# A change to a kernel

A Trainium2 kernel in raw Bass. Each change is traced through the code before it is run; then its result is given, and at the end why.

## The inputs

From the reference program:

~~~python
kernel_name = 'mk_seq_postln_d1_jaxref_r4_9dc92a'
_drawn_inputs = setup_inputs
def setup_inputs(seed: int=0):
    np.random.seed(seed)
    _w = jnp.asarray
    def _L0_attn_setup():
        import jax, jax.numpy as jnp
        import numpy as np
        D_MODEL = 256
        D_STATE = 64
        EXPAND = 2
        D_INNER = D_MODEL * EXPAND
        DT_RANK = 32
        B, L = (4, 1024)
        key = jax.random.key(seed)
        ks = jax.random.split(key, 8)
        s = lambda fan_in: 1.0 / np.sqrt(fan_in)
        return {'x': jax.random.normal(ks[0], (B, L, D_MODEL), dtype=jnp.float32), 'W_in': jax.random.uniform(ks[1], (2 * D_INNER, D_MODEL), minval=-s(D_MODEL), maxval=s(D_MODEL)), 'conv_w': jax.random.uniform(ks[2], (D_INNER, 1, 4), minval=-s(4), maxval=s(4)), 'conv_b': jax.random.uniform(ks[3], (D_INNER,), minval=-s(4), maxval=s(4)), 'W_x': jax.random.uniform(ks[4], (DT_RANK + 2 * D_STATE, D_INNER), minval=-s(D_INNER), maxval=s(D_INNER)), 'W_dt': jax.random.uniform(ks[5], (D_INNER, DT_RANK), minval=-s(DT_RANK), maxval=s(DT_RANK)), 'b_dt': jax.random.uniform(ks[6], (D_INNER,), minval=-s(DT_RANK), maxval=s(DT_RANK)), 'W_out': jax.random.uniform(ks[7], (D_MODEL, D_INNER), minval=-s(D_INNER), maxval=s(D_INNER))}
    _L0_attn_in = _L0_attn_setup()
    def _L0_ffn_setup():
        import jax, jax.numpy as jnp
        import numpy as np
        E = 16
        K = 4
        NG = 4
        TG = 2
        SCALE = 2.5
        NORM_TOPK = True
        H = 256
        I = 128
        SH_I = I * 2
        B, S = (2, 512)
        key = jax.random.key(seed)
        ks = jax.random.split(key, 9)
        def w(k, shape, fan_in):
            return jax.random.normal(k, shape, jnp.float32) * (1.0 / np.sqrt(fan_in))
        return {'hidden_states': jax.random.normal(ks[0], (B, S, H), jnp.float32), 'gate_w': w(ks[1], (E, H), H), 'gate_bias': jnp.zeros((E,), jnp.float32), 'Wg': w(ks[2], (E, I, H), H), 'Wu': w(ks[3], (E, I, H), H), 'Wd': w(ks[4], (E, H, I), I), 'Ws_g': w(ks[5], (SH_I, H), H), 'Ws_u': w(ks[6], (SH_I, H), H), 'Ws_d': w(ks[7], (H, SH_I), SH_I)}
    _L0_ffn_in = _L0_ffn_setup()
    _d = {'L0_attn_x': _L0_attn_in['x'], 'L0_attn_W_in': _L0_attn_in['W_in'], 'L0_attn_conv_w': _L0_attn_in['conv_w'], 'L0_attn_conv_b': _L0_attn_in['conv_b'], 'L0_attn_W_x': _L0_attn_in['W_x'], 'L0_attn_W_dt': _L0_attn_in['W_dt'], 'L0_attn_b_dt': _L0_attn_in['b_dt'], 'L0_attn_W_out': _L0_attn_in['W_out'], 'L0_ffn_gate_w': _L0_ffn_in['gate_w'], 'L0_ffn_gate_bias': _L0_ffn_in['gate_bias'], 'L0_ffn_Wg': _L0_ffn_in['Wg'], 'L0_ffn_Wu': _L0_ffn_in['Wu'], 'L0_ffn_Wd': _L0_ffn_in['Wd'], 'L0_ffn_Ws_g': _L0_ffn_in['Ws_g'], 'L0_ffn_Ws_u': _L0_ffn_in['Ws_u'], 'L0_ffn_Ws_d': _L0_ffn_in['Ws_d']}
    _x0 = _d['L0_attn_x']
    _d['L0_attn_x'] = jax.random.normal(jax.random.fold_in(jax.random.key(seed), 1), (2, 2048, 256), dtype=_x0.dtype)
    del _x0
    return _d
def setup_inputs(seed=0):
    import zlib
    import numpy as np
    out = dict(_drawn_inputs(seed))
    spreads = {'L0_ffn_gate_bias': (0.0, 0.1)}
    factors = {'L0_attn_W_x': 6.592, 'L0_attn_W_dt': 6.322, 'L0_attn_b_dt': 5.03}
    for name, (base, spread) in spreads.items():
        noise = np.random.default_rng([zlib.crc32(name.encode()), seed]).standard_normal(out[name].shape)
        drawn = base * np.exp(spread * noise) if base else spread * noise
        out[name] = jnp.asarray(drawn.astype(out[name].dtype))
    for name, factor in factors.items():
        out[name] = (out[name] * factor).astype(out[name].dtype)
    return out
~~~

## The kernel

This version passes the check below. Parts that the changes do not touch are left out, as marked.

~~~python
import concourse.bass as bass
from concourse import mybir
from contextlib import ExitStack
P = 128
F32 = mybir.dt.float32
F32R = mybir.dt.float32r
BF16 = mybir.dt.bfloat16
I32 = mybir.dt.int32
ALU = mybir.AluOpType
ACT = mybir.ActivationFunctionType
AX_X = mybir.AxisListType.X
EPS = 1e-5
SCALE = 2.5
TOP = 4
# ... lines 15 to 19 left out
def mamba_moe(nc, x_tok, x_T, w_in_T, conv_w, conv_b, w_x_T, w_dt_T, b_dt, w_out_T,
              gate_w_T, gate_bias, wg_T, wu_T, wd_T, ws_g_T, ws_u_T, ws_d_T, out, seq_len):
    N, D = x_tok.shape
    DI = w_in_T.shape[1] // 2
    R = w_dt_T.shape[0]
    TAPS = conv_w.shape[2]
    E, _, I = wg_T.shape
    SH = ws_d_T.shape[0]
    T = 512
    NT = N // T
    SUB = T // P
    KD, KI, KS = D // P, DI // P, SH // P
    NG = 4
    EG = E // NG
    ROW = D + 2 * E
    HALVES = 2
    HT = NT // HALVES
    CAP = N + P
    IDLE = E * CAP
    RING = 4
# ... lines 40 to 46 stand in the diff
    gu_hi_buf = nc.dram_tensor("gu_hi_buf", (P, E * KD * 2 * I), F32).ap()
    d_hi_buf = nc.dram_tensor("d_hi_buf", (P, E * D), F32).ap()
    with ExitStack() as ctx:
        def sb(name, shape, dt=F32, scope=ctx):
            return scope.enter_context(nc.sbuf_tensor(name, shape, dt))
        def sem(name):
            return ctx.enter_context(nc.semaphore(name))
        psum = ctx.enter_context(nc.psum_tensor("psum", [P, 8, T], F32))
        res = sb("res", [P, N // P, D])
        ident = sb("ident", [P, P])
        counts = sb("counts", [P, NT + 1, E])
# ... lines 58 to 75 stand in the diff
        o_var, o_neg_half, o_newton, o_half_bits = (row[0][:, 0, i * NORMED:(i + 1) * NORMED] for i in range(8, 12))
        o_half_bits = o_half_bits.bitcast(I32)
        o_rstd, o_shift = ([row[0][:, 1, i * NORMED:(i + 1) * NORMED] for i in v] for v in ((0, 1), (2, 3)))
        assert 12 * NORMED <= ROW
        p0 = ExitStack()
        raw_gu = sb("raw_gu", [P, E, KD, 2 * I], F32, p0)
# ... lines 82 to 113 left out
        before = p1sb("before", [P, NG, NG])
# ... lines 115 to 138 left out
        ROWS = len(row)
# ... lines 140 to 149 left out
        t_hi, t_lo = ([p2sb(f"{n}{i}", [P, KD, T], F32R) for i in range(2)] for n in ("t_hi", "t_lo"))
        e_act = p2sb("e_act", [P, SUB, I])
        a_hi, a_lo = p2sb("a_hi", [P, T], F32R), p2sb("a_lo", [P, T], F32R)
        y_out = [p2sb(f"y_out{i}", [P, SUB, D]) for i in range(2)]
        y_in = [p2sb(f"y_in{i}", [P, TOP, D]) for i in range(SUB)]
        y_out += y_in[0:2]
# ... lines 156 to 162 stand in the diff
        names = """w_in_in w_x_in w_dt_in w_out_in gate_in w_sgu_in w_sd_in consts_in
            win_h win_l wdt_h wdt_l wdt_step gw_h gw_l wsgu_h wsgu_l
            ones_ready keep_one keep_ready pre_zero id_zero id_ready tri_one tri_ready before_one before_ready const_ready
            xT_in xtok_in x_hi_done x_lo_done x_mm z_mm x_evac z_evac halo_in halo_step halo_done conv_step halo_added
            xc_done m_done
            wx_mm dt_hi dt_lo dt_ones wdt_mm abs_done exp_done ln_done sp_done y_done
            wout_mm ln_in bn bn_mv norm_step norm_ready x1_done xt_mm x1T_h x1T_l
            gate_mm gate_sum gate_exp route_step sel_done rank_mm routed sent0 sent1 sent2
            sgu_mm ssilu h_done sd_mm res_done
# ... lines 172 to 179 stand in the diff
            if isinstance(n, int):
                return at_least(eng, name, n)
            n = eng.to_reg(n)
            eng.wait_ge(s["ones_ready"], 1)
            eng.wait_ge(s[name], n)
        def at_least(eng, name, n):
# ... lines 186 to 192 stand in the diff
        NORM_STEPS = 4 + 3 * NEWTON
        NQ = NTILES // SUB
        def quad(j, u):
            return RING * j + u, u % RING, j + u // RING, u % 2
        def table_values(eng, table, q, most):
            return nc.values_load_multi_w_load_instructions(
                table[0:1, bass.ds(SUB * q, SUB)], engines=(eng.engine,), min_val=0, max_val=most,
# ... lines 200 to 206 stand in the diff
        assert NB - HG >= HB and EARLY < FIRST_DONE
        def half_of(j, u):
            return int((j if isinstance(j, int) else j.min_val) * RING + u >= HQ)
        def each_quad(iteration):
            for q in range(NQ):
                iteration(0, q)
        LAG = 4
        def block_beside(q):
            n = q - HQ - LAG
# ... lines 216 to 221 stand in the diff
        def out_slot(j, u):
            return u % RING if half_of(j, u) == 0 else u % 2
        def y_left(eng, j, u):
# ... lines 225 to 227 left out
            if half_of(j, u) == 0:
                at_least(eng, f"y_sent{slot}_0", 16 * SUB * (turn + 1))
            else:
# ... lines 231 to 242 stand in the diff
        GU_PIECES, PIECES = E * GU_COLS // WCOLS, (E * GU_COLS + E * D_COLS) // WCOLS
        def piece(i, gu, d):
            if i < GU_PIECES:
# ... lines 246 to 250 left out
        assert sum(map(len, PIECES_OF)) == PIECES
        def up_bank(q):
            return 0 if q <= DEEP or (q - DEEP) % 2 == 0 else 2
        def x_turned(q, k):
            if q >= DEEP + 2:
                return psum[:, 5, :]
# ... lines 257 to 263 stand in the diff
        PAIRS = KI // 2
        def x_bank(c):
            return c % 2
        DT_BANK = 2
# ... lines 268 to 272 left out
        def _(sp_):
# ... lines 274 to 286 left out
            sp_.dma_start(gbias[:, :], gate_bias.to_broadcast([P, E])).then_inc(s["consts_in"], 16)
# ... lines 288 to 323 left out
            for t in range(NT - 1):
# ... lines 325 to 333 left out
                if t == 0:
                    at_least(sp_, "pad_ready", 1)
                    sp_.dma_start(x_buf[IDLE:IDLE + P, :], pad_row[:, :]).then_inc(s["pads_out"], 16)
# ... lines 337 to 340 left out
            def load_gu(first, end):
                sp_.dma_start(ew_gu_hi[:, first:end, :, :].rearrange("p e k i -> p (e k i)").bitcast(F32),
                              gu_hi_buf[:, first * GU_COLS:end * GU_COLS]).then_inc(s["gu_hi_in"], 16)
            def load_d(first, end):
                sp_.dma_start(ew_d_hi[:, first:end, :].rearrange("p e d -> p (e d)").bitcast(F32),
                              d_hi_buf[:, first * D_COLS:end * D_COLS]).then_inc(s["d_hi_in"], 16)
# ... lines 347 to 361 left out
            def load_results(g, i, u, n):
                at_least(sp_, f"y_used{u}", n - 1)
                sp_.dma_start(y_in[u][:, :, :], y_buf.rearrange("(n p k) d -> p n k d", k=TOP, p=P)
                              [:, bass.ds(SUB * g + i, 1), :, :].squeeze(1)).then_inc(s[f"y_in{u}"], 16)
            def load_tiles(j, u):
                q, slot, turn, _ = quad(j, u)
# ... lines 368 to 373 left out
                at_least(sp_, "y_id_done", SUB * (q - RING + 1))
                at_least(sp_, "e_mul", SUB * (q - RING + 1))
                for i, first in enumerate(table_values(sp_, tile_at, q, IDLE)):
# ... lines 377 to 383 stand in the diff
                    load_weights_down()
                for g in range(EQ):
                    if PADS_AT[g] == q:
# ... lines 387 to 398 stand in the diff
                          res[:, SUB * g:SUB * (g + 1), :]).then_inc(s["stored"], 16)
            at_least(sp_, "stored", 16 * HALVES * HG)
        @block.gpsimd
        def _(pool):
            nc.gpsimd.memset(ident[:, :], 0.0).then_inc(s["id_zero"], 1)
# ... lines 404 to 423 left out
            nc.gpsimd.memset(pad_row[:, D + E:ROW], float(TOP * N)).then_inc(s["pad_ready"], 1)
            def halo(t):
# ... lines 426 to 428 left out
                nc.gpsimd.tensor_tensor(halo_kept[:, :, :], halo_x[:, :, :],
                                        keep[:, bass.ds(t, 1)].unsqueeze(2).to_broadcast([P, KI, HALO]),
                                        ALU.mult).then_inc(s["halo_step"], 1)
# ... lines 432 to 442 left out
            def gate_product(t, chunks):
                at_least(pool, "wout_mm", 2 * t)
                for c in chunks:
                    at_least(pool, "xc_done", KI * t + c + 1)
                    at_least(pool, "z_evac", KI * t + c + 1)
                    nc.gpsimd.tensor_tensor(m[:, c, :], xc[:, c, :], zs[:, c, :], ALU.mult).then_inc(s["m_done"], 1)
            def send(t, blocks=range(SUB)):
                at_least_alone(pool, "routed", t + 1)
                at_least_alone(pool, "x1_done", SUB * (t + 1))
                for b in blocks:
                    for k in range(TOP):
                        nc.gpsimd.indirect_dma_start(
                            out=x_buf, out_offset=bass.IndirectOffsetOnAxis(ap=row_id[t % ROWS][:, b, k:k + 1], axis=0),
                            in_=row[t % ROWS][:, b, :], in_offset=None).then_inc(s[f"sent{t % ROWS}"], 16)
# ... lines 457 to 471 left out
                    gate_product(t + 1, range(0, 2))
                if halos:
                    halo(t + 2)
# ... lines 475 to 482 stand in the diff
                q, slot, turn, par = quad(j, u)
                if isinstance(q, int) and q == LATE_SENDS:
                    send(NT - 1)
                y_sent = y_out[out_slot(j, u)]
                at_least_alone(pool, "y_evac", q + 1)
                at_least_alone(pool, "y_id_done", SUB * (q + 1))
                for i in range(SUB):
                    nc.gpsimd.indirect_dma_start(
                        out=y_buf, out_offset=bass.IndirectOffsetOnAxis(ap=y_ids[:, q % IDS, i:i + 1], axis=0),
# ... lines 492 to 500 stand in the diff
            return pe.matmul(o, w_lo, v_hi, start=False, stop=stop)
        @block.tensor
        def _(pe):
            def project(o, t, j):
                for k in range(KD):
                    mm = split_mm(pe, o, win_hi[:, k, j * P:(j + 1) * P], win_lo[:, k, j * P:(j + 1) * P],
# ... lines 507 to 526 left out
            def dt_in(t):
                at_least(pe, "z_evac", KI * t + KI - 1)
                for c in range(KI):
                    at_least(pe, "xc_done", KI * t + c + 1)
                    mm = pe.matmul(psum[0:3 * R, DT_BANK, :], wx[:, c, :], xc[:, c, :],
                                   start=c == 0, stop=c == KI - 1)
                mm.then_inc(s["wx_mm"], 1)
# ... lines 534 to 542 left out
            def out_proj(t):
                at_least(pe, "y_done", PAIRS * (t + 1))
                for b in range(SUB):
                    o = psum[:, 4 + b // 2, (b % 2) * D:(b % 2 + 1) * D]
                    for c in range(KI):
                        mm = pe.matmul(o, m[:, c, b * P:(b + 1) * P], wout[:, c, :], start=c == 0, stop=c == KI - 1)
                    if b % 2:
                        mm.then_inc(s["wout_mm"], 1)
            def transposes(t):
                at_least(pe, "x1_done", SUB * (t + 1))
                for k in range(KD):
                    for b in range(SUB):
                        mm = pe.transpose(psum[:, 4 + k, b * P:(b + 1) * P], row[t % ROWS][:, b, k * P:(k + 1) * P], ident[:, :])
                    mm.then_inc(s["xt_mm"], 1)
            def gate(t):
# ... lines 558 to 563 left out
                for b in range(SUB):
                    r = slice(b * P, (b + 1) * P)
                    for k in range(KD):
                        o = psum[:, 3, b * 2 * E:(b + 1) * 2 * E]
                        pe.matmul(o, x1T_hi[:, k, r], gw_split[:, k, :], start=k == 0, stop=False)
                        mm = pe.matmul(o, x1T_lo[:, k, r], gw_split[:, k, :], start=False, stop=k == KD - 1)
                mm.then_inc(s["gate_mm"], 1)
            def shared_up(t, i):
                at_least(pe, "res_done", 2 * t)
                at_least(pe, "h_done", KS * t + i)
                for j in range(2):
                    c = slice(j * SH + i * P, j * SH + (i + 1) * P)
                    for k in range(KD):
                        mm = split_mm(pe, psum[:, 6 + j, :], wsgu_hi[:, k, c], wsgu_lo[:, k, c],
                                      x1T_hi[:, k, :], x1T_lo[:, k, :], k == 0, k == KD - 1)
                mm.then_inc(s["sgu_mm"], 1)
            def ranks(t):
# ... lines 581 to 587 left out
                for b in range(SUB):
                    mm = pe.matmul(psum[:, 3, 3 * SUB * E:(3 * SUB + 1) * E], ones[:, :], sel[:, b, :],
                                   start=b == 0, stop=b == SUB - 1)
                mm.then_inc(s["rank_mm"], 1)
            def shared_down(t):
                at_least(pe, "h_done", KS * (t + 1))
                for b in range(SUB):
                    o = psum[:, 6 + b // 2, (b % 2) * D:(b % 2 + 1) * D]
                    for c in range(KS):
                        mm = pe.matmul(o, sh[:, c, b * P:(b + 1) * P], wsd[:, c, :], start=c == 0, stop=c == KS - 1)
                    if b % 2:
                        mm.then_inc(s["sd_mm"], 1)
            def table_mm(h):
# ... lines 601 to 604 left out
                for i, v in enumerate((tile_ef, tile_row)):
                    mm = pe.matmul(table_bank(h, i), v[:, :], ident[:, 0:LISTED[h]], start=True, stop=True)
                mm.then_inc(s["table_mm"], 1)
# ... lines 608 to 660 left out
            def turn_x(j, u, ks=range(KD)):
                q, slot, turn, par = quad(j, u)
                at_least(pe, f"tile_in{slot}", 16 * SUB * (turn + 1))
                for k in ks:
# ... lines 665 to 670 left out
                    for i in range(SUB):
                        mm = pe.transpose(x_turned(q, k)[:, i * P:(i + 1) * P],
                                          tiles_in[:, slot, i, k * P:(k + 1) * P], ident[:, :])
                    mm.then_inc(s["t_mm"], 1)
            def gate_up(j, u, experts):
# ... lines 676 to 683 left out
                for i, e in enumerate(experts):
                    o = psum[:, up_bank(q) + i // 2, (i % 2) * 2 * I:(i % 2 + 1) * 2 * I]
                    r = slice(i * P, (i + 1) * P)
                    for k in range(KD):
# ... lines 688 to 690 left out
                        mm = pe.matmul(o, t_lo[par][:, k, r], w_hi, start=False, stop=k == KD - 1)
                mm.then_inc(s["gu_mm"], 1)
            def turn_act(j, u):
# ... lines 694 to 696 left out
                for i in range(SUB):
                    mm = pe.transpose(psum[:, 4, i * P:(i + 1) * P], e_act[:, i, :], ident[:, :])
                mm.then_inc(s["at_mm"], 1)
            def down(j, u, experts):
# ... lines 701 to 706 left out
                for i, e in enumerate(experts):
# ... lines 708 to 712 left out
                    mm = pe.matmul(o, a_lo[:, r], w_hi, start=False, stop=True)
                mm.then_inc(s["y_mm"], 1)
# ... lines 715 to 754 left out
            gate_up(0, 0, tile_experts(0))
            gate(t)
            turn_x(0, 1)
# ... lines 758 to 771 stand in the diff
            def split_x(t):
                at_least(act, "xT_in", 16 * (t + 1))
                at_least(act, "x_mm", KI * t)
                at_least(act, "z_mm", KI * t)
                A(x_hi[:, :, :], xT[:, :, :], ACT.Copy).then_inc(s["x_hi_done"], 1)
            def conv_in(t, chunks):
                for c in chunks:
# ... lines 779 to 784 left out
                    A(halo_x[:, c, :], psum[:, x_bank(c), T - HALO:T], ACT.Copy).then_inc(s["halo_in"], 1)
# ... lines 786 to 919 left out
            def out_norm(k):
                first, end = NORMS[k]
# ... lines 922 to 985 left out
        def _(dve):
# ... lines 987 to 989 left out
            def inverse_root(v, neg_half, half_bits, y, h, name, n):
                def then(ins):
                    nonlocal n
                    n = n + 1
                    ins.then_inc(s[name], 1)
                    dve.wait_ge(s[name], n)
# ... lines 996 to 1042 left out
            def norm_in(t, halves):
                at_least(dve, "xtok_in", 16 * (t + 1))
                for h in halves:
                    at_least(dve, "wout_mm", 2 * t + h + 1)
                    V.scalar_tensor_tensor(xtok[:, 2 * h:2 * h + 2, :], xtok[:, 2 * h:2 * h + 2, :], 2.0,
                                           psum[:, 4 + h, :].rearrange("p (b d) -> p b d", d=D),
                                           ALU.mult, ALU.add).then_inc(s["ln_in"], 1)
                    at_least(dve, "ln_in", 2 * t + h + 1)
                    for b in range(2 * h, 2 * h + 2):
                        V.bn_stats(stats[:, b, :], xtok[:, b, :]).then_inc(s["bn"], 1)
            def layer_norm(t):
# ... lines 1054 to 1062 left out
                V.scalar_tensor_tensor(shift[:, :], mv[:, :, 0], -1.0, rstd[:, :],
                                       ALU.mult, ALU.mult).then_inc(s["norm_ready"], 1)
# ... lines 1065 to 1069 left out
            def shared_act(t, i):
                at_least(dve, "ssilu", KS * t + i + 1)
                at_least(dve, "sd_mm", 2 * t)
                V.tensor_tensor(sh[:, i, :], sg[:, i, :], psum[:, 7, :], ALU.mult).then_inc(s["h_done"], 1)
            def residual(t):
                at_least(dve, "x1_done", SUB * (t + 1))
                for h in range(2):
                    at_least(dve, "sd_mm", 2 * t + h + 1)
                    V.scalar_tensor_tensor(res[:, bass.ds(t * SUB + 2 * h, 2), :], row[t % ROWS][:, 2 * h:2 * h + 2, 0:D], 2.0,
                                           psum[:, 6 + h, :].rearrange("p (b d) -> p b d", d=D),
                                           ALU.mult, ALU.add).then_inc(s["res_done"], 1)
# ... lines 1081 to 1089 left out
            def gate_logits(t):
                dve.wait_ge(s["gate_mm"], t + 1)
                at_least(dve, "rank_mm", t)
                V.tensor_reduce(score[:, :, :], psum[:, 3, 0:2 * SUB * E].rearrange("p (b i e) -> p b e i", i=2, e=E),
                                axis=AX_X, op=ALU.add).then_inc(s["gate_sum"], 1)
# ... lines 1095 to 1149 left out
            def place(t):
# ... lines 1151 to 1160 left out
                V.tensor_scalar(row_id[t % ROWS][:, :, :], pos8[:, :, 0:TOP], 1.0, None, ALU.subtract).then_inc(s["routed"], 1)
                assert done[0] == STEPS, done[0]
            table_n = [0]
            def then(ins):
# ... lines 1165 to 1213 stand in the diff
            def table_out(h):
                at_least(dve, "table_mm", h + 1)
                for i, v in enumerate((tile_e, tile_at)):
# ... lines 1217 to 1264 left out
            V.tensor_tensor(win_lo[:, :, :], win_f, f32(win_hi[:, :, :]), ALU.subtract).then_inc(s["win_l"], 1)
# ... lines 1266 to 1268 left out
            dve.wait_ge(s["keep_one"], 2)
            for t in range(0, NT, seq_len // T):
                V.memset(keep[:, t:t + 1], 0.0).then_inc(s["keep_ready"], 1)
# ... lines 1272 to 1280 stand in the diff
                conv(0, c)
                if c % 2:
                    conv_halo(0, c // 2)
# ... lines 1284 to 1287 left out
            V.tensor_tensor(wdt_f[bias, :], wdt_f[bias, :], f32(wdt[bias, :]), ALU.subtract).then_inc(s["wdt_step"], 1)
# ... lines 1289 to 1291 left out
            V.scalar_tensor_tensor(wdt[bias, :], wdt_f[bias, :], ident[bias, 3 * R + 1:3 * R + 2], f32(wdt[bias, :]),
                                   ALU.mult, ALU.add).then_inc(s["wdt_step"], 1)
            dve.wait_ge(s["wdt_step"], 3)
            V.tensor_tensor(wdt[low, :], wdt_f[low, :], f32(wdt[low, :]), ALU.subtract).then_inc(s["wdt_l"], 1)
            dt_low(0)
            dve.wait_ge(s["gw_h"], 1)
            V.tensor_tensor(gw_lo, gw[:, :, :], f32(gw_hi), ALU.subtract).then_inc(s["gw_l"], 1)
            dve.wait_ge(s["wsgu_h"], 1)
# ... lines 1300 to 1306 stand in the diff
                return table_values(dve, tile_e, q, E - 1)
            def turned_low(j, u, k):
                q, slot, turn, par = quad(j, u)
                at_least(dve, "t_h", KD * q + k + 1)
                V.tensor_tensor(t_lo[par][:, k, :], x_turned(q, k), f32(t_hi[par][:, k, :]), ALU.subtract) \
                 .then_inc(s["t_l"], 1)
            def weigh(j, u):
# ... lines 1314 to 1318 left out
                for i, e in enumerate(experts):
                    V.scalar_tensor_tensor(e_act[:, i, :], g_act[:, i, :], tiles_in[:, slot, i, bass.ds(D + e, 1)],
                                           up[:, i, I:2 * I], ALU.mult, ALU.mult).then_inc(s["e_mul"], 1)
            def act_low(j, u):
                q, slot, turn, par = quad(j, u)
                at_least(dve, "a_h", q + 1)
                V.tensor_tensor(a_lo[:, :], psum[:, 4, :], f32(a_hi[:, :]), ALU.subtract).then_inc(s["a_l"], 1)
            def block_sum(g, i, u, n):
# ... lines 1327 to 1329 left out
                V.tensor_tensor(y[:, 0:2, :], y[:, 0:2, :], y[:, 2:4, :], ALU.add).then_inc(s["y_paired_dve"], 1)
                at_least(dve, "y_paired_dve", SUB * g + i + 1)
                V.tensor_tensor(y[:, 0, :], y[:, 0, :], y[:, 1, :], ALU.add).then_inc(s["y_summed"], 1)
                at_least(dve, "y_summed", SUB * g + i + 1)
                V.tensor_tensor(x2, x2, y[:, 0, :], ALU.add).then_inc(s[f"y_used{u}"], 1)
                at_least_alone(dve, f"y_used{u}", n)
                b = SUB * g + i
                V.bn_stats(o_stats[:, b % BESIDE, :], x2).then_inc(s["o_bn"], 1)
            def norm(k):
                first, end = NORMS[k]
                n, steps = end - first, NORM_STEPS * k
                for i in range(n):
                    at_least(dve, "o_bn", first + i + 1)
                    V.bn_aggr(o_mv[:, i, :], o_stats[:, i, :]).then_inc(s["o_agg"], 1)
                at_least(dve, "o_agg", end)
                V.tensor_scalar(o_var[:, 0:n], o_mv[:, 0:n, 1], EPS, None, ALU.add).then_inc(s["o_norm"], 1)
                dve.wait_ge(s["o_norm"], steps + 1)
                if k >= 2:
                    at_least(dve, "o_done", NORMS[k - 2][1])
                rstd, shift = o_rstd[k % 2][:, 0:n], o_shift[k % 2][:, 0:n]
                inverse_root(o_var[:, 0:n], o_neg_half[:, 0:n], o_half_bits[:, 0:n], rstd, o_newton[:, 0:n],
                             "o_norm", steps + 1)
                V.scalar_tensor_tensor(shift, o_mv[:, 0:n, 0], -1.0, rstd, ALU.mult, ALU.mult) \
                 .then_inc(s["o_ready"], 1)
# ... lines 1354 to 1414 left out
            each_quad(iteration)
            act_low(0, NQ - 1)
            norm(0)
# ... lines 1418 to 1433 stand in the diff
                i = b - first
                V.tensor_scalar(res[:, b, :], sum_of(b // SUB, b % SUB), o_rstd[1][:, i:i + 1], o_shift[1][:, i:i + 1],
                                ALU.mult, ALU.add).then_inc(s["o_done_dve"], 1)
# ... lines 1437 to 1477 left out
~~~

## The check

Each version is built for the chip and then run in the instruction-level simulator with its race detector on. The run must end, and the outputs must be finite and agree with the reference within bounds. A version can fail by a data race, a semaphore race, a deadlock, NaN or inf, wrong values, a read of memory that it has not written, or a refusal by the build. The simulator fills memory that was never written with NaN and refuses most reads of bytes that still belong to an earlier tile. The race detector takes semaphore waits and drains, with what follows from them, as order. Queue order serves between TensorE's matmuls and transposes, except in the row-tile case below; on another engine it does not order a compute instruction's write after an earlier compute instruction's read, whatever the distance. It also counts as data races, when nothing orders them, two engines on one PSUM bank and 32-partition quadrant, reads included; two matmuls from different row tiles of one tiling mode into one bank and quadrant; and two Pool instructions in which different Q7 cores both read or both write the same 16 partitions, the cores being counted from each operand's start partition. A wait on an engine's compute instruction covers its earlier compute instructions. Most reads of SBUF or PSUM bytes last written under another tensor's name are refused, padding included.

## Change 1, to the kernel above

~~~diff
--- before.py
+++ after.py
@@ -40,7 +40,9 @@
     EARLY = (HT * T * TOP - E * (P - 1)) // P // (SUB * RING) * SUB * RING
     NTILES = -(-(N * TOP + E * (P - 1)) // P // (SUB * RING)) * SUB * RING
     FIRST_DONE = -(-(HT * T * TOP + E * (P - 1)) // P // (SUB * RING)) * SUB * RING
+    MOST_DONE = -(-((NT - 1) * T * TOP + E * (P - 1)) // P // (SUB * RING)) * SUB * RING
     LISTED = (EARLY, NTILES - EARLY)
+    CLASSES = 3
     HALO = TAPS - 1
     x_buf = nc.dram_tensor("x_buf", (IDLE + P, ROW), F32).ap()
     y_buf = nc.dram_tensor("y_buf", (TOP * N, D), F32).ap()
@@ -58,18 +60,23 @@
         pad_row = sb("pad_row", [P, ROW])
         region = counts[:, 0, :]
         LEAD = 1
-        row_step = sb("row_step", [P, 2 * E])
-        ntile_i = row_step[:, :].bitcast(I32)
-        ends = [sb(f"ends{i}", [P, LEAD + 2 * E]) for i in range(4)]
-        starts = sb("starts", [P, 2 * E + 1])
+        full_step = sb("full_step", [P, E])
+        full_i = full_step[:, :].bitcast(I32)
+        full_ends, full, full_rows = (sb(n, [P, E]) for n in ("full_ends", "full", "full_rows"))
         tile_no = sb("tile_no", [P, 1])
-        seg_len = ends[3][:, LEAD:LEAD + 2 * E]
         tile_ef, tile_row = sb("tile_ef", [P, 1]), sb("tile_row", [P, 1])
         tile_e = sb("tile_e", [1, NTILES], I32)
         tile_at = sb("tile_at", [1, NTILES], I32)
         pad_at = sb("pad_at", [1, E], I32)
         row = [sb(f"row{i}", [P, SUB, ROW]) for i in range(2)]
         row_id = [sb(f"row_id{i}", [P, SUB, TOP], I32) for i in range(2)]
+        NSEG = CLASSES * E
+        row_step, past, ends, taken, starts = (row[0][:, 2 + i // 4, (i % 4) * (LEAD + NSEG):(i % 4 + 1) * (LEAD + NSEG)]
+                                               for i in range(5))
+        ntile_i = row_step.bitcast(I32)
+        segs = slice(LEAD, LEAD + NSEG)
+        seg_len = taken[:, segs]
+        assert 4 * (LEAD + NSEG) <= ROW
         NORMED = 12
         o_stats = row[0][:, 0, 0:6 * NORMED].rearrange("p (b s) -> p b s", s=6)
         o_mv = row[0][:, 0, 6 * NORMED:8 * NORMED].rearrange("p (b s) -> p b s", s=2)
@@ -156,7 +163,11 @@
         ew_d_hi = p2sb("ew_d_hi", [P, E, D], F32R)
         p2.close()
         p3 = ctx.enter_context(ExitStack())
-        y_in += [sb(f"y_in{i}", [P, TOP, D], F32, p3) for i in range(SUB, 2 * SUB)]
+        LATE_IN = SUB * HT // 2
+        y_in += [sb(f"y_in{SUB + i}", [P, TOP, D], F32, p3) for i in range(LATE_IN)]
+        sb("between", [P, E * D + RING * SUB * ROW], F32, p3)
+        y_in += [sb(f"y_in{SUB + i}", [P, TOP, D], F32, p3) for i in range(LATE_IN, 2 * LATE_IN)]
+        assert LATE_IN * TOP * D <= E * KD * 2 * I
         win_f = sp[:, :, :].rearrange("p a b -> p (a b)").rearrange("p (k n) -> p k n", k=KD)
         wsgu_f = sh[:, :, :]
         wdt_f = sg[0:KDT, 0, :]
@@ -172,8 +183,9 @@
             raw_in table_step table_mm table_done pad_at_done pad_ready pads_out w_high w_low w_stored gu_hi_in d_hi_in
             tile_in0 tile_in1 tile_in2 tile_in3 t_mm t_h t_l gu_mm g_silu e_mul at_mm a_h a_l y_mm
             y_evac y_id_done y_sent0_0 y_sent1_0 y_sent2_0 y_sent3_0 y_sent0_1 y_sent1_1
-            y_in0 y_in1 y_in2 y_in3 y_in4 y_in5 y_in6 y_in7 y_paired
-            y_used0 y_used1 y_used2 y_used3 y_used4 y_used5 y_used6 y_used7 y_paired_dve y_summed
+            y_in0 y_in1 y_in2 y_in3 y_in4 y_in5 y_in6 y_in7 y_in8 y_in9 y_in10 y_in11 y_in12 y_in13 y_in14 y_in15
+            y_in16 y_in17 y_in18 y_in19 y_paired y_total
+            y_used0 y_used1 y_used2 y_used3 y_paired_dve y_summed
             o_bn o_agg o_norm o_ready o_done o_done_dve stored""".split()
         s = {n: sem(n) for n in names}
         def at_least_alone(eng, name, n):
@@ -186,7 +198,7 @@
             if isinstance(n, int) and n <= 0:
                 return
             eng.wait_ge(s[name], n)
-        TABLE_STEPS = (10, 21)
+        TABLE_STEPS = (10, 27)
         def table_bank(h, i):
             at = (3 * SUB + 1) * E + i * LISTED[h]
             return psum[0:1, (3, 4)[h], at:at + LISTED[h]]
@@ -200,7 +212,7 @@
                 skip_runtime_bounds_check_because="the table is clamped to these bounds")[1]
         def is_first(j, u):
             return isinstance(j, int) and j == 0 and u == 0
-        EQS = EARLY // SUB
+        EQS, BQ = EARLY // SUB, MOST_DONE // SUB
         HQ, HB = FIRST_DONE // SUB, FIRST_DONE // SUB // RING
         NB = NTILES // SUB // RING
         HG = HT
@@ -216,6 +228,11 @@
             return [(n // SUB, n % SUB)] if 0 <= n < BESIDE else []
         BESIDE = NQ - HQ - LAG
         blocks_behind = [(n // SUB, n % SUB) for n in range(BESIDE, SUB * HG)]
+        LATE_BLOCKS = range(SUB * HG, SUB * 2 * HG)
+        MOST_BLOCKS, LAST_BLOCKS = LATE_BLOCKS[:SUB * (HG - 1)], LATE_BLOCKS[SUB * (HG - 1):]
+        DIRECT = MOST_BLOCKS[0:5]
+        PAIRED_POOL = MOST_BLOCKS[5:11]
+        PAIRED_DVE = [*MOST_BLOCKS[11:], *LAST_BLOCKS]
         NORMS = ((0, BESIDE), (BESIDE, SUB * HG), (SUB * HG, SUB * (HG + 2)), (SUB * (HG + 2), SUB * 2 * HG))
         assert max(b - a for a, b in NORMS) <= NORMED
         ACT_NORMED = SUB * (2 * HG - 1)
@@ -231,12 +248,11 @@
                 at_least(eng, f"y_sent{par}_1", 16 * SUB * (RING // 2 * (turn - HB) + slot // 2 + 1))
         def out_free(eng, j, u):
             y_left(eng, j, u - (RING if half_of(j, u) == 0 or half_of(j, u - 2) == 0 else 2))
-        def results_sent(eng, h):
+        def results_sent(eng, h, end):
             for b in range((RING, 2)[h]):
-                at_least(eng, f"y_sent{b}_{h}", 16 * SUB * (HQ // RING, (NQ - HQ) // 2)[h])
-        def slots_of(g):
-            n = g - HG
-            return [((i + SUB) if n % 2 == 0 else i, n // 2 + 1 if n % 2 == 0 else HG + n // 2 + 1) for i in range(SUB)]
+                at_least(eng, f"y_sent{b}_{h}", 16 * SUB * (end // RING if h == 0 else (end - HQ) // 2))
+        def late_slot(b):
+            return SUB + b - SUB * HG
         def sum_of(g, i):
             return psum[:, 2 * (g - HG) + i // 2, (i % 2) * D:(i % 2 + 1) * D]
         GU_COLS, D_COLS = KD * 2 * I, D
@@ -257,7 +273,7 @@
             return psum[:, 2 if k == 0 else 1 if q == 0 else 5, :]
         TABLE_TILE = HT + 1
         GU_FREE, D_FREE = (5, 13), 6
-        LATE_GATE, LATE_RANKS, LATE_SENDS, LATE_TABLE = 1, 4, 5, 7
+        LATE_GATE, LATE_RANKS, LATE_SENDS, LATE_TABLE = 1, 4, 4, 7
         DEEP = 5
         PADS_AT = (9, 10, 11, 11)
         HALO_STEPS = 5
@@ -377,7 +393,7 @@
                     sp_.dma_start(tiles_in[:, slot, i, :], x_buf[bass.ds(first, P), :]) \
                        .then_inc(s[f"tile_in{slot}"], 16)
                 if q - 1 == HQ + LAG:
-                    results_sent(sp_, 0)
+                    results_sent(sp_, 0, HQ)
                 for g, i in block_beside(q - 1):
                     load_results(g, i, i, g + 1)
                 if q == RING - 1:
@@ -387,12 +403,21 @@
                         at_least(sp_, "pad_at_done", 1)
                         pads(g)
             each_quad(load_tiles)
-            for g, i in block_beside(NQ - 1) + blocks_behind:
-                load_results(g, i, i, g + 1)
-            results_sent(sp_, 1)
-            for g in range(HG, HALVES * HG):
-                for i, (u, n) in enumerate(slots_of(g)):
-                    load_results(g, i, u, n)
+            def load_late(blocks):
+                for b in blocks:
+                    load_results(b // SUB, b % SUB, late_slot(b), 1)
+            behind = block_beside(NQ - 1) + blocks_behind
+            parts = HG - 1
+            for k in range(parts):
+                for g, i in behind[:3] if k == 0 else behind[k + 2:k + 3]:
+                    load_results(g, i, i, g + 1)
+                if k == 0:
+                    results_sent(sp_, 1, BQ)
+                    at_least(sp_, "gu_mm", NQ)
+                load_late(MOST_BLOCKS[SUB * k:SUB * (k + 1)])
+            assert len(behind) == parts + 2
+            results_sent(sp_, 1, NQ)
+            load_late(LAST_BLOCKS)
             g = 2 * HG - 1
             at_least(sp_, "o_done_dve", SUB)
             sp_.dma_start(out.rearrange("(n p) d -> p n d", p=P)[:, SUB * g:SUB * (g + 1), :],
@@ -475,8 +500,8 @@
             for t in range(NT):
                 tile(t, t > 1, t == 0, t < NT - 2, t == NT - 1)
             send(NT - 2)
-            def pair(g, i, u, n):
-                at_least(pool, f"y_in{u}", 16 * n)
+            def pair(u):
+                at_least(pool, f"y_in{u}", 16)
                 nc.gpsimd.tensor_tensor(y_in[u][:, 0:2, :], y_in[u][:, 0:2, :], y_in[u][:, 2:4, :], ALU.add) \
                          .then_inc(s["y_paired"], 1)
             def send_results(j, u):
@@ -492,9 +517,8 @@
                         in_=y_sent[:, i, :], in_offset=None, bounds_check=TOP * N - 1, oob_is_err=False) \
                       .then_inc(s[f"y_sent{out_slot(j, u)}_{half_of(j, u)}"], 16)
             each_quad(send_results)
-            for g in range(HG, HALVES * HG):
-                for i, (u, n) in enumerate(slots_of(g)):
-                    pair(g, i, u, n)
+            for b in PAIRED_POOL:
+                pair(late_slot(b))
         def split_mm(pe, o, w_hi, w_lo, v_hi, v_lo, start, stop):
             pe.matmul(o, w_hi, v_hi, start=start, stop=False)
             pe.matmul(o, w_hi, v_lo, start=False, stop=False)
@@ -758,14 +782,24 @@
             shared_up(t, 0)
             each_quad(iteration)
             down(0, NQ - 1, tile_experts(NQ - 1))
-            at_least(pe, "y_evac", NQ)
-            for g in range(HG, HALVES * HG):
-                for i, (u, n) in enumerate(slots_of(g)):
-                    at_least(pe, "y_paired", SUB * (g - HG) + i + 1)
-                    terms = (res[:, SUB * g + i, :], y_in[u][:, 0, :], y_in[u][:, 1, :])
-                    for k, v in enumerate(terms):
-                        mm = pe.matmul(sum_of(g, i), ident[:, :], v, start=k == 0, stop=k == len(terms) - 1)
-                    mm.then_inc(s[f"y_used{u}"], 1)
+            for b in LATE_BLOCKS:
+                u = late_slot(b)
+                terms = TOP
+                if b in DIRECT:
+                    at_least(pe, f"y_in{u}", 16)
+                else:
+                    terms = TOP // 2
+                    if b in PAIRED_POOL:
+                        at_least(pe, "y_paired", PAIRED_POOL.index(b) + 1)
+                    else:
+                        at_least(pe, "y_paired_dve", SUB * HG + PAIRED_DVE.index(b) + 1)
+                if b == LAST_BLOCKS[0]:
+                    at_least(pe, "y_evac", NQ)
+                mm = pe.matmul(sum_of(b // SUB, b % SUB), ident[:, :], res[:, b, :], start=True, stop=False)
+                for k in range(terms):
+                    mm = pe.matmul(sum_of(b // SUB, b % SUB), ident[:, :], y_in[u][:, k, :], start=False,
+                                   stop=k == terms - 1)
+                mm.then_inc(s["y_total"], 1)
         @block.scalar
         def _(act):
             A = nc.scalar.activation
@@ -1165,49 +1199,57 @@
                 table_n[0] += 1
                 ins.then_inc(s["table_step"], 1)
                 dve.wait_ge(s["table_step"], table_n[0])
-            seg = slice(LEAD, LEAD + E)
-            segs = slice(LEAD, LEAD + 2 * E)
             tile_bits = P.bit_length() - 1
             def ones_row(n):
                 return ones_f[:, :, :].rearrange("p b e -> p (b e)")[:, 0:n]
             def first_table():
-                then(V.tensor_tensor(ntile_i[:, 0:E], counts[:, HT, :], region, ALU.subtract))
-                then(V.tensor_scalar(ntile_i[:, 0:E], ntile_i[:, 0:E], tile_bits, None, ALU.arith_shift_right))
-                then(V.tensor_copy(ends[0][:, seg], ntile_i[:, 0:E]))
-                then(V.tensor_scalar(row_step[:, 0:E], ends[0][:, seg], -float(P), float(CAP), ALU.mult, ALU.add))
-                then(V.tensor_tensor_scan(ends[2][:, seg], ones_row(E), ends[0][:, seg], 0.0, ALU.mult, ALU.add))
-                then(V.tensor_tensor(ends[0][:, seg], tile_no[:, :].to_broadcast([P, E]), ends[2][:, seg], ALU.is_ge))
-                then(V.tensor_tensor(ends[1][:, seg], ends[0][:, seg], row_step[:, 0:E], ALU.mult))
-                then(V.tensor_reduce(tile_ef[:, :], ends[0][:, seg], axis=AX_X, op=ALU.add))
-                then(V.tensor_reduce(tile_row[:, :], ends[1][:, seg], axis=AX_X, op=ALU.add))
+                then(V.tensor_tensor(full_i, counts[:, HT, :], region, ALU.subtract))
+                then(V.tensor_scalar(full_i, full_i, tile_bits, None, ALU.arith_shift_right))
+                then(V.tensor_copy(full[:, :], full_i))
+                then(V.tensor_scalar(full_step[:, :], full[:, :], -float(P), float(CAP), ALU.mult, ALU.add))
+                then(V.tensor_tensor_scan(full_ends[:, :], ones_row(E), full[:, :], 0.0, ALU.mult, ALU.add))
+                then(V.tensor_tensor(full[:, :], tile_no[:, :].to_broadcast([P, E]), full_ends[:, :], ALU.is_ge))
+                then(V.tensor_tensor(full_rows[:, :], full[:, :], full_step[:, :], ALU.mult))
+                then(V.tensor_reduce(tile_ef[:, :], full[:, :], axis=AX_X, op=ALU.add))
+                then(V.tensor_reduce(tile_row[:, :], full_rows[:, :], axis=AX_X, op=ALU.add))
                 then(V.scalar_tensor_tensor(tile_row[:, :], tile_no[:, :], float(P), tile_row[:, :], ALU.mult, ALU.add))
                 assert table_n[0] == TABLE_STEPS[0], table_n
             def second_sizes():
                 V.tensor_copy(pad_at[:, :], counts[0:1, NT, :]).then_inc(s["pad_at_done"], 1)
                 at_least(dve, "table_mm", 1)
-                for i, t in enumerate((HT, NT)):
+                at_least(dve, "sent0", 16 * SUB * TOP * len(range(0, NT, ROWS)))
+                then(V.memset(taken[:, 0:LEAD], 0.0))
+                for i, t in enumerate((HT, NT - 1, NT)):
                     then(V.scalar_tensor_tensor(ntile_i[:, i * E:(i + 1) * E], counts[:, t, :], float(P - 1), region,
                                                 ALU.add, ALU.subtract))
-                then(V.tensor_scalar(ntile_i[:, :], ntile_i[:, :], tile_bits, None, ALU.arith_shift_right))
-                then(V.tensor_copy(ends[1][:, segs], ntile_i[:, :]))
-                ceil_first, ceil_all = ends[1][:, seg], ends[1][:, LEAD + E:LEAD + 2 * E]
-                then(V.tensor_scalar(ends[3][:, seg], ends[2][:, seg], float(EARLY), None, ALU.min))
-                then(V.tensor_tensor(ends[0][:, seg], ends[3][:, seg], ends[3][:, LEAD - 1:LEAD - 1 + E], ALU.subtract))
-                then(V.scalar_tensor_tensor(starts[:, 0:E], ends[0][:, seg], float(P), region, ALU.mult, ALU.add))
-                then(V.scalar_tensor_tensor(starts[:, E:2 * E], ceil_first, float(P), region, ALU.mult, ALU.add))
-                then(V.tensor_tensor(seg_len[:, 0:E], ceil_first, ends[0][:, seg], ALU.subtract))
-                then(V.tensor_tensor(seg_len[:, E:2 * E], ceil_all, ceil_first, ALU.subtract))
-                then(V.tensor_tensor(row_step[:, :], starts[:, 1:2 * E + 1], starts[:, 0:2 * E], ALU.subtract))
-                then(V.scalar_tensor_tensor(row_step[:, :], seg_len, -float(P), row_step[:, :], ALU.mult, ALU.add))
-                then(V.tensor_tensor_scan(ends[2][:, segs], ones_row(2 * E), seg_len, 0.0, ALU.mult, ALU.add))
+                then(V.tensor_scalar(ntile_i[:, 0:NSEG], ntile_i[:, 0:NSEG], tile_bits, None, ALU.arith_shift_right))
+                then(V.tensor_copy(past[:, segs], ntile_i[:, 0:NSEG]))
+                tiles_to = past[:, segs]
+                first = slice(LEAD, LEAD + E)
+                then(V.tensor_scalar(taken[:, first], full_ends[:, :], float(EARLY), None, ALU.min))
+                then(V.tensor_tensor(full[:, :], taken[:, first], taken[:, 0:E], ALU.subtract))
+                then(V.scalar_tensor_tensor(starts[:, 0:E], full[:, :], float(P), region, ALU.mult, ALU.add))
+                for c in range(1, CLASSES):
+                    then(V.scalar_tensor_tensor(starts[:, c * E:(c + 1) * E], tiles_to[:, (c - 1) * E:c * E], float(P),
+                                                region, ALU.mult, ALU.add))
+                then(V.memset(starts[:, NSEG:NSEG + 1], float(IDLE)))
+                then(V.tensor_tensor(seg_len[:, 0:E], tiles_to[:, 0:E], full[:, :], ALU.subtract))
+                then(V.tensor_tensor(seg_len[:, E:NSEG], tiles_to[:, E:NSEG], tiles_to[:, 0:NSEG - E], ALU.subtract))
+                then(V.tensor_tensor(row_step[:, 0:NSEG], starts[:, 1:NSEG + 1], starts[:, 0:NSEG], ALU.subtract))
+                then(V.scalar_tensor_tensor(row_step[:, 0:NSEG], seg_len, -float(P), row_step[:, 0:NSEG],
+                                            ALU.mult, ALU.add))
+                then(V.tensor_tensor_scan(ends[:, 0:NSEG], ones_row(NSEG), seg_len, 0.0, ALU.mult, ALU.add))
             def second_rows():
-                then(V.tensor_tensor(ends[0][:, segs], tile_no[:, :].to_broadcast([P, 2 * E]), ends[2][:, segs], ALU.is_ge))
-                then(V.tensor_tensor(ends[1][:, segs], ends[0][:, segs], row_step[:, :], ALU.mult))
-                then(V.tensor_reduce(tile_ef[:, :], ends[0][:, segs], axis=AX_X, op=ALU.add))
-                then(V.tensor_reduce(tile_row[:, :], ends[1][:, segs], axis=AX_X, op=ALU.add))
-                then(V.tensor_scalar(ends[0][:, seg][:, 0:1], tile_ef[:, :], E - 0.5, -float(E), ALU.is_gt, ALU.mult))
-                then(V.scalar_tensor_tensor(tile_ef[:, :], tile_ef[:, :], 2.0 * E - 1, ends[0][:, seg][:, 0:1],
+                behind, rows = past[:, 0:NSEG], taken[:, 0:NSEG]
+                then(V.tensor_tensor(behind, tile_no[:, :].to_broadcast([P, NSEG]), ends[:, 0:NSEG], ALU.is_ge))
+                then(V.tensor_tensor(rows, behind, row_step[:, 0:NSEG], ALU.mult))
+                then(V.tensor_reduce(tile_ef[:, :], behind, axis=AX_X, op=ALU.add))
+                then(V.tensor_reduce(tile_row[:, :], rows, axis=AX_X, op=ALU.add))
+                for c in range(1, CLASSES):
+                    then(V.tensor_scalar(full[:, c:c + 1], tile_ef[:, :], c * E - 0.5, -float(E), ALU.is_gt, ALU.mult))
+                then(V.scalar_tensor_tensor(tile_ef[:, :], tile_ef[:, :], float(NSEG - 1), full[:, 1:2],
                                             ALU.min, ALU.add))
+                then(V.tensor_tensor(tile_ef[:, :], tile_ef[:, :], full[:, 2:3], ALU.add))
                 then(V.scalar_tensor_tensor(tile_row[:, :], tile_no[:, :], float(P), tile_row[:, :], ALU.mult, ALU.add))
                 then(V.tensor_scalar(tile_row[:, :], tile_row[:, :], starts[:, 0:1], float(IDLE), ALU.add, ALU.min))
                 assert table_n[0] == sum(TABLE_STEPS), table_n
@@ -1272,9 +1314,6 @@
             V.memset(ones_f[:, :, :], 1.0).then_inc(s["pre_zero"], 1)
             V.memset(block_start[:, :, 1:E], 1.0).then_inc(s["pre_zero"], 1)
             V.memset(block_start[:, :, 0:1], 0.0).then_inc(s["pre_zero"], 1)
-            for v in ends:
-                V.memset(v[:, 0:LEAD], 0.0).then_inc(s["pre_zero"], 1)
-            V.memset(starts[:, 2 * E:2 * E + 1], float(IDLE)).then_inc(s["pre_zero"], 1)
             x_low(0)
             dve.wait_ge(s["consts_in"], 48)
             for c in range(KI):
@@ -1300,7 +1339,7 @@
             V.tensor_tensor(wsgu_lo[:, :, :], wsgu_f, f32(wsgu_hi[:, :, :]), ALU.subtract).then_inc(s["wsgu_l"], 1)
             dve.wait_ge(s["before_ready"], 1)
             dve.wait_ge(s["const_ready"], 3)
-            dve.wait_ge(s["pre_zero"], 4 + len(ends))
+            dve.wait_ge(s["pre_zero"], 3)
             for t in range(NT - 1):
                 tile(t, t == 0, t < NT - 2)
             def tile_experts(q):
@@ -1418,16 +1457,26 @@
             for g, i in blocks_behind:
                 block_sum(g, i, i, g + 1)
             norm(1)
-            for k in (2, 3):
+            def pair(b):
+                u = late_slot(b)
+                at_least(dve, f"y_in{u}", 16)
+                V.tensor_tensor(y_in[u][:, 0:2, :], y_in[u][:, 0:2, :], y_in[u][:, 2:4, :], ALU.add) \
+                 .then_inc(s["y_paired_dve"], 1)
+            def total_stats(k):
                 first, end = NORMS[k]
-                at_least(dve, "o_ready", k)
                 for b in range(first, end):
-                    g, i = b // SUB, b % SUB
-                    u, n = slots_of(g)[i]
-                    if i % 2 == 0:
-                        at_least(dve, f"y_used{u + 1}", n)
-                    V.bn_stats(o_stats[:, b - first, :], sum_of(g, i)).then_inc(s["o_bn"], 1)
-                norm(k)
+                    at_least(dve, "y_total", b - SUB * HG + 2 - b % 2)
+                    V.bn_stats(o_stats[:, b - first, :], sum_of(b // SUB, b % SUB)).then_inc(s["o_bn"], 1)
+            at_least(dve, "o_ready", 2)
+            for b in MOST_BLOCKS[11:]:
+                pair(b)
+            total_stats(2)
+            norm(2)
+            for b in LAST_BLOCKS:
+                pair(b)
+            at_least(dve, "o_ready", 3)
+            total_stats(3)
+            norm(3)
             dve.wait_ge(s["o_ready"], len(NORMS))
             first, end = NORMS[-1]
             for b in range(ACT_NORMED, end):
~~~

### Trace

**Step 1. The hunks.**
- Constants: `MOST_DONE`, `CLASSES`.
- Tables: `full_step`, `full_ends`, `full`, `full_rows` are new. `row_step`, `past`, `ends`, `taken` and `starts` become slices of `row[0]` blocks 2 and 3.
- p3: `y_in` grows to 20 tensors around an unused `between`.
- Semaphores: y_in8 to y_in19 and `y_total` are added; y_used4 to y_used7 go.
- `TABLE_STEPS` becomes (10, 27); block lists, `results_sent`, `late_slot` and `LATE_SENDS` change.
- SP loads the late blocks earlier, into one slot each.
- Pool pairs six blocks, DVE five; PE sums five directly, and its `y_evac` wait moves to the last four.
- DVE: three-class table, fewer `pre_zero` memsets, new tail.

**Step 2. Numbers.** N=4096, NT=8, HT=4, E=16. EARLY=48, NTILES=144, FIRST_DONE=80. MOST_DONE comes from 14336+2032=16368 rows, 128 tiles. So EQS=12, HQ=20, BQ=32, NQ=36 and BESIDE=12. LATE_BLOCKS is 16..31, MOST is 16..27 and LAST is 28..31. DIRECT is 16..20, Pool has 21..26, DVE has 27 and 28..31. Slots run from 4 to 19, all named. `behind` is blocks 11..15, and `parts + 2` is 5, as asserted.

**Step 3. Is the three-class table right?** `taken[:, first]` is the clipped running end, with a zero lead set by the memset. `full` is the early tiles per expert. Starts are region plus 128 times `full`, then times the ceilings after tiles 4 and 7 (`counts` rows HT and NT-1). Lengths are ceil4−full, ceil7−ceil4, ceil8−ceil7. The telescoped `row_step` sum gives start_s + 128·(tile − tiles before). At 48 segments behind, the row is at or above IDLE and is clamped. The expert number is min(ef, 47) minus 16 past 15.5 and minus 16 past 31.5; 48 gives 15. Both corrections are computed before `tile_ef` changes. Values agree.

`then` calls: second_sizes has 1+3+1+1+1+1+1+2+1+2+2+1=17, second_rows has 2+2+2+1+1+1+1=10. That is 27. The first table has 10.

**Step 4. Are scratch bytes overwritten while needed?** `behind` takes `past` after `tiles_to` is finished, and `rows` takes `taken` after the scan read `seg_len`. `full_ends` survives the first table. `row_step` is read as floats only after the float subtract rewrote it. `ones_row(48)` needs 48 columns of `ones_f`, whose shape is left out; its `p b e` form suggests SUB·E=64.

**Step 5. Does the scratch race with users of `row[0]`?** Its last tile is 6, whether ROWS is 2 or 3, and tile 7 uses `row[1]`. The scatters read it; `at_least(dve, "sent0", 16 * SUB * TOP * len(range(0, NT, ROWS)))` is their full total, so no partial DMA count can satisfy it. The Trainium skill says only the full increment means all data has landed. PE transposes of tile 6 precede the awaited `table_mm`. DVE's own read in `residual(6)` needs a later DVE wait; place(7), which yields counts[NT], runs a self-waiting step chain, though its lines are left out. The norm scratch uses blocks 0 and 1, these slices 2 and 3, so they are disjoint. Each slice is 49 wide, and 196 ≤ 288.

**Step 6. Removed memsets.** Three `pre_zero` increments remain and the wait asks for 3. `starts[:, 48]` and the `taken` lead are now written in second_sizes before their reads. The other slices are written over 0:48 or `segs` before being read.

**Step 7. Can `LATE_SENDS` = 4 block Pool?** Pool waits for `routed` 8 before sending q=4. Ranks happen at iteration 4. ACT's evacuation into the four first-half slots first needs y_sent of q=4 at q=8. Routing needs none of that, so no cycle appears in the printed lines.

**Step 8. SP's partial wait.** `results_sent(sp_, 1, BQ)` asks 64·6=384 on y_sent0_1 and y_sent1_1, which end at 512. Could q=32 increments help to meet it? Evacuation of q=32 goes through `out_free`, whose `y_left` for q=30 asks 64·(2·2+1+1)=384. Pool issues q=32 only after `y_evac` 33. So 384 is reached first; slot 1 is alike with q=31. Classes 0 and 1 fit in 128 tiles, so tokens of tiles 0 to 6 are all sent by then. Later scatters write only tile 7 rows or drop out-of-bounds ids.

**Step 9. Memory under late y_in.** Eight tensors of 1024 words are 8192 words, which is E·KD·2I. `between` spans E·D and the tile ring. The p2 allocation order lies in lines left out. The SP wait on `gu_mm` 36 covers every gate/up weight read, and earlier uses are long past. If the two groups lie on gate/up weight arrays, as the assertion implies, it suffices. Each late buffer is DMA-written before any read. `load_results(..., 1)` calls `at_least` with 0, which returns before looking up the missing y_used4+ name.

**Step 10. PE before `y_evac`.** Blocks 16..27 use banks 0..5. The last gate/up is in banks 0 and 1, q=34 in 2 and 3, activations in 4, turned x in 5. Readers are ACT's silu and copies and DVE's weigh and subtracts. `down(35)` consumes `a_lo`, whose DVE instruction follows e_mul and waits for `a_h`; its own waits are left out, but the operand forces them. This clears 0 to 5. Banks 6 and 7 belong to blocks 28..31, behind the `y_evac` 36 wait; the down output bank is not printed, yet it is what remains.

**Step 11. Sharing a bank.** Two blocks share each bank, and the second's `start=True` clears the bits of the first. The Trainium skill says a clear touches bits and not data, and the first block is complete by then. Does DVE read half a bank while PE writes the other? The wait is b−16+2−b%2: b=16 asks 2, b=17 asks 2, b=30 and b=31 ask 16. Pairs are finished first.

**Step 12. Tail order.** Block 21 needs y_paired 1, 26 needs 6. Block 27 needs y_paired_dve 17, and the first-half sums supply 16. DVE pairs 27 before `total_stats(2)`, which needs y_total 8, blocks 16..23, all from SP and Pool. Then norm(2), pairs 28..31, y_total 16. SP's block 15 load waits for y_used3 of block 11, already loaded. No cycle. `o_ready` 2 and 3 precede the rewrites of `o_stats`. Output writes to `res` follow `o_ready`, hence `y_total`, hence PE's reads of the same blocks.

**Step 13. Weighing.** No fault is found on the printed lines. The riskiest access is the late y_in load over the p2 weights, closed by `at_least(sp_, "gu_mm", NQ)` provided the unseen layout matches; next is PE writing banks 0 to 5 before `y_evac`, closed through `a_l`. The forecast is a pass, with the residual doubt on the unseen p2 order.

Verdict before the run: it passes the check (chance of passing: 82 in 100).

### Result

The version passed the check. It also gave the right result on a Trainium2 chip.

## Why change 1 passed

A near version failed with a data race:

~~~text
PsumBankConflict: PSUM bank conflict (core 0): DVE READ(psum) and the earlier PE WRITE(psum) both use PSUM bank 0, partitions 0-31, and nothing orders them: the earlier instruction is PE instruction #2878 and engine DVE is only synchronized with PE instructions through #2873.
Prior Instruction I-10366 :  PE Matmult out=[dt.float32@psum_set+256:[[4096, 128], [1, 256]]] in=[dt.float32@y_in5_set+768:[[1024, 128], [1, 256]], dt.float32@ident_set:[[128, 128], [1, 128]]] start_tensor_calc=False stop_tensor_calc=True tile_size=(128, 128) tile_position=(0, 0)  update:S[y_total]++1
[cut]
~~~

From that version to this one:

~~~diff
--- before.py
+++ after.py
@@ -1466,5 +1466,5 @@
                 first, end = NORMS[k]
                 for b in range(first, end):
-                    at_least(dve, "y_total", b - SUB * HG + 1)
+                    at_least(dve, "y_total", b - SUB * HG + 2 - b % 2)
                     V.bn_stats(o_stats[:, b - first, :], sum_of(b // SUB, b % SUB)).then_inc(s["o_bn"], 1)
             at_least(dve, "o_ready", 2)
~~~

Each PSUM bank holds two late blocks. `sum_of` puts an even block in columns 0 to 255 and the next odd block in columns 256 to 511. The tensor engine fills the odd half straight after the even one, so `bn_stats` on the even half must wait for both.

`at_least(dve, "y_total", b - SUB * HG + 2 - b % 2)` asks 2 for blocks 16 and 17, and 16 for blocks 30 and 31, so the bank is finished before either half is read.

The near version asked `b - SUB * HG + 1`, which is 1 for block 16. Block 17 takes five matmuls: `res`, then four terms from `y_in5`. The message names PE #2878, writing `psum_set+256` from `y_in5_set+768`, the last of those five. DVE was synchronized only through #2873, the last matmul of block 16.

The halves are disjoint, but the check and the message go by bank and 32-partition quadrant. The PSUM page calls the same overlap a hardware error, a TensorE write against a VectorE read included. The near version on a chip: not run.

The early writes to banks 0 to 5 and the late loads over old weights raised no report. Their deciding lines are partly left out.

The trace in hindsight. The forecast was right. Step 11 decided it: it asked whether DVE reads half a bank while PE writes the other, and worked the wait out as 2, 2, 16, 16. That overlap is the exact fault of the near version.

Step 13 ranked the late loads and the early PE writes as riskiest, and passed over this wait.

One claim of step 5 is doubtful: it says that the PE transposes of tile 6 precede the awaited `table_mm`. The wait is for the first `table_mm`, and `TABLE_TILE = HT + 1` hints that it comes before the transposes of tile 6; its call is left out. The safer ground is the `sent0` wait: the scatters of tile 6 wait for `routed`, and its routing needs the gate, which reads the transposed tile. Steps 4 (the width of `ones_f`), 5 (the chain in `place`), 7 (routing and ACT's evacuation), 8 (that evacuation calls `out_free`), 9 (the p2 order) and 10 (the waits of `down`, and the bank of its output) rest on left-out lines or a guess. The pass reports no fault in those places in the simulated run, and the chip gave the right result.

To carry over. When a change gives per-block waits to a reader of sums packed two to a PSUM bank, check that the wait for the first block also covers the matmuls of the block sharing its bank, since disjoint columns do not separate the engines.
